# A change to a kernel

A Trainium2 kernel in raw Bass. Each change is traced through the code before it is run; then its result is given, and at the end why.

## The inputs

From the reference program:

~~~python
kernel_name = 'mk_pixart_resid_d2_seqx_r2_9dcc82'
~~~

The reference program's inputs, by name, type and shape:

~~~text
x: float32 [4, 2048, 512]
ctx_1024: float32 [4, 154, 512]
condB_tau: float32 [4]
fside_BxS2_0: float32 [4, 154]
L0_xcond_Wq: float32 [512, 512]
L0_xcond_bq: float32 [512]
L0_xcond_Wk: float32 [512, 512]
L0_xcond_bk: float32 [512]
L0_xcond_Wv: float32 [512, 512]
L0_xcond_bv: float32 [512]
L0_xcond_Wo: float32 [512, 512]
L0_xcond_bo: float32 [512]
L0_ffn_gate_weight: float32 [32, 512]
L0_ffn_gate_up_proj: float32 [32, 768, 512]
L0_ffn_down_proj: float32 [32, 512, 384]
L1_xcond_Wq: float32 [512, 512]
L1_xcond_bq: float32 [512]
L1_xcond_Wk: float32 [512, 512]
L1_xcond_bk: float32 [512]
L1_xcond_Wv: float32 [512, 512]
L1_xcond_bv: float32 [512]
L1_xcond_Wo: float32 [512, 512]
L1_xcond_bo: float32 [512]
L1_ffn_routing_token: float32 [512]
L1_ffn_light_gamma: float32 [512]
L1_ffn_light_w1: float32 [512, 256]
L1_ffn_light_b1: float32 [256]
L1_ffn_light_w2: float32 [256, 512]
L1_ffn_light_b2: float32 [512]
L1_ffn_heavy_gamma: float32 [512]
L1_ffn_heavy_w1: float32 [512, 2048]
L1_ffn_heavy_b1: float32 [2048]
L1_ffn_heavy_w2: float32 [2048, 512]
L1_ffn_heavy_b2: float32 [512]
~~~

## The kernel

This version passes the check below. Parts that the changes do not touch are left out, as marked.

~~~python
from contextlib import ExitStack
import math
import concourse.bass as bass
from concourse import mybir
F32 = mybir.dt.float32
F32R = mybir.dt.float32r
BF16 = mybir.dt.bfloat16
I32 = mybir.dt.int32
ALU = mybir.AluOpType
ACT = mybir.ActivationFunctionType
AX = mybir.AxisListType.X
P = 128
B, SEQ, D = 4, 2048, 512
# ... lines 14 to 25 left out
E, F, CAP, TOPK = 32, 384, 512, 8
FC = F // P
CC = CAP // P
# ... lines 29 to 31 left out
LIGHT, HEAVY = 256, 2048
HC = HEAVY // P
XW = D + E
XS = D + 4
# ... lines 36 to 38 left out
class Sems:
    def __init__(self, nc, ctx, tag, names):
        self.by = {n: nc.alloc_semaphore(f"{tag}_{n}") for n in names.split()}
        def give_back():
            nc.clear_and_free_semaphores(list(self.by.values()))
            nc.all_engine_barrier()
        ctx.callback(give_back)
    def __getitem__(self, name):
        return self.by[name]
# ... lines 48 to 53 left out
def rows(dram, group, width=None):
    v = dram[bass.ds(group * GTOK, GTOK), 0:width] if width else dram[bass.ds(group * GTOK, GTOK), :]
    return v.rearrange("(s p) d -> p s d", p=P)
def constants(nc, ctx, c):
    c["ident"] = ctx.enter_context(nc.sbuf_tensor("ident", [P, P], F32))
    c["ps"] = ctx.enter_context(nc.psum_tensor("ps", [P, 8, 512], F32))
    with ExitStack() as own:
        s = Sems(nc, own, "cst", "zero")
# ... lines 62 to 68 left out
def reached(engine, sem, value):
    if not (isinstance(value, int) and value <= 0):
        engine.wait_ge(sem, value)
def kv_tables(nc, ctx, tag):
    def sb(name, shape, dt=F32):
        return ctx.enter_context(nc.sbuf_tensor(f"{tag}_{name}", shape, dt))
# ... lines 75 to 80 left out
    k["high"], k["low"] = (sb(f"k_{part}", [P, B, GROUPS, KEYS], F32R) for part in ("high", "low"))
# ... lines 82 to 93 left out
def store_keys(sp, scr, l, k, half, s):
    two = slice(2 * half, 2 * half + 2)
    for h in range(HG):
        r = slice(DK * h, DK * (h + 1))
        for at, rows_of in ((0, k["high"]), (DK, k["high"]), (2 * DK, k["low"])):
# ... lines 99 to 131 left out
def key_value_phase(nc, a, scr, c):
    with ExitStack() as ctx:
        def sb(name, shape, dt=F32):
            return ctx.enter_context(nc.sbuf_tensor(f"kv_{name}", shape, dt))
        k = kv_tables(nc, ctx, "kv")
        delta = sb("delta", [P, B, KEYS])
        dhigh, dlow = (sb(f"delta_{part}", [P, B, KEYS], F32R) for part in ("high", "low"))
        zero = sb("zero", [TROWS, D])
        ps = c["ps"]
        s = Sems(nc, ctx, "kv", "zeroed ctx_in wk_in wv_in tau_in delta_in tail scaled dscaled dhigh dlow kf khigh matmul "
                              "evacuated cleared stored")
        block = ctx.enter_context(nc.Block())
# ... lines 144 to 175 left out
        def _(dve):
            dve.memset(zero[:], 0.0).then_inc(s["zeroed"], 1)
            dve.wait_ge(s["tau_in"], 32)
            dve.tensor_scalar(k["tau"][:], k["tau"][:], 1.0 / math.sqrt(DK), None, ALU.mult).then_inc(s["scaled"], 1)
            dve.wait_ge(s["scaled"], 1)
            for j in range(KV_JOBS):
                bank = j % 8
                if j == 8:
                    dve.wait_ge(s["delta_in"], 16)
                    dve.tensor_scalar(delta[:], delta[:], 1.0 / math.sqrt(DK), None, ALU.mult).then_inc(s["dscaled"], 1)
# ... lines 186 to 188 left out
                    dve.tensor_tensor(dlow[:], delta[:], dhigh[:].bitcast(F32), ALU.subtract).then_inc(s["dlow"], 1)
                    dve.wait_ge(s["wv_in"], 32)
                dve.wait_ge(s["matmul"], j + 1)
                if j < 8:
                    n, half = j % 4, j // 4
                    two = slice(2 * half, 2 * half + 2)
                    for b in (2 * half, 2 * half + 1):
                        dve.tensor_scalar(k["kf"][:, j % 2, b % 2, :], ps[:, bank, (b % 2) * KEYS:(b % 2 + 1) * KEYS],
                                          k["bk"][:, n:n + 1], k["tau"][:, b:b + 1], ALU.add, ALU.mult).then_inc(s["kf"], 1)
# ... lines 198 to 200 left out
                    op = dve.tensor_tensor(k["low"][:, two, n, :], k["kf"][:, j % 2],
                                           k["high"][:, two, n, :].bitcast(F32), ALU.subtract)
# ... lines 203 to 207 left out
def token_phase(nc, l, a, scr, c, x_in, x_rows):
    gate = l == 0
    with ExitStack() as ctx:
        def sb(name, shape, dt=F32):
            return ctx.enter_context(nc.sbuf_tensor(f"t{l}_{name}", shape, dt))
        wq = [sb(f"wq_{part}", [P, DC, D], F32R) for part in ("high", "low")]
        wo = [sb(f"wo_{part}", [P, DC, D], F32R) for part in ("high", "low")]
# ... lines 215 to 218 left out
        xnT = [sb(f"xnT_{part}", [P, DC, D], F32R) for part in ("high", "low")]
        oT = [sb(f"oT_{part}", [P, 6, D], F32R) for part in ("high", "low")]
        qhigh, qlow = (sb(f"q_{part}", [P, 2, D], F32R) for part in ("high", "low"))
# ... lines 222 to 240 left out
        ps = c["ps"]
        s = Sems(nc, ctx, f"t{l}",
# ... lines 243 to 247 left out
        block = ctx.enter_context(nc.Block())
# ... lines 249 to 420 left out
        def _(pool):
# ... lines 422 to 432 left out
            def weight_low(w, raw, k, name):
                pool.tensor_tensor(w[1][:, k, :], raw[:, k, 0:D], w[0][:, k, :].bitcast(F32),
                                   ALU.subtract).then_inc(s[name], 1)
            def query_low(j, n):
                pool.wait_ge(s["q_high"], DC * j + n + 1)
                pool.tensor_tensor(qlow[:, n % 2, :], qT[:, n % 2, :], qhigh[:, n % 2, :].bitcast(F32),
                                   ALU.subtract).then_inc(s["q_low"], 1)
            def normalize(i, v):
                reached(pool, s["inv"], UNITS * i + v + 1)
                p = pr[:, v % 4]
                pool.tensor_tensor(p, p, inv[:, v, :].unsqueeze(1).to_broadcast([P, KEYS, HG]),
                                   ALU.mult).then_inc(s["normed"], 1)
# ... lines 445 to 482 left out
        def _(dve):
            def statistics(which, kind, n, src, tiles):
                for t in tiles:
                    dve.bn_stats(stat[:, which, t, :], src[:, t, :]).then_inc(s[kind + "_stats"], 1)
                if TG - 1 not in tiles:
# ... lines 488 to 492 left out
            def normed(which, kind, n, src, dst, done, tiles):
                dve.wait_ge(s[kind + "_rstd"], n + 1)
                for t in tiles:
                    dve.tensor_scalar(dst[:, t, 0:D], src[:, t, :], mv[:, which, t, 0:1],
                                      rstd[:, which, t:t + 1], ALU.subtract, ALU.mult).then_inc(s[done], 1)
# ... lines 498 to 528 left out
            def x_low(j, k):
                dve.wait_ge(s["xnT_high"], DC * j + k + 1)
                dve.tensor_tensor(xnT[1][:, k, :], ps[:, T_BANK, :], xnT[0][:, k, :].bitcast(F32),
                                  ALU.subtract).then_inc(s["xnT_low"], 1)
            def o_low(i, par, g):
                dve.wait_ge(s["oT_high"], GROUPS * i + g + 1)
                k = o_slot(par, g)
                dve.tensor_tensor(oT[1][:, k, :], ps[:, B_BANK, :], oT[0][:, k, :].bitcast(F32),
                                  ALU.subtract).then_inc(s["oT_out"], 1)
# ... lines 538 to 542 left out
            def logits(j):
# ... lines 544 to 552 left out
                dve.tensor_copy(c["logits"][:, bass.ds(j * TG * E, TG * E)],
                                logit[:].rearrange("p t e -> p (t e)"))
                dve.wait_ge(s["top"], j + 1)
                dve.tensor_copy(c["top8"][:, bass.ds(j * TG * TOPK, TG * TOPK)],
                                top[:].rearrange("p t k -> p (t k)")).then_inc(s["side_out"], 1)
            def dot(j, t):
                reached(dve, s["dot"], TG * j + t)
                dve.tensor_tensor_reduce(out=junk[:], in0=z[:, t, 0:D], in1=rt[:], scale=1.0,
                                         scalar=0.0, op0=ALU.mult, op1=ALU.add,
                                         accum_out=score[:, t:t + 1]).then_inc(s["dot"], 1)
            def turn(i, par, prev2, prev, cur, nxt, nxt2, before, batch):
# ... lines 564 to 566 left out
                for at in range(2 * UNITS):
# ... lines 568 to 616 left out
                    if prev2 and not gate:
# ... lines 618 to 621 left out
                        if at == SSQ:
                            dve.wait_ge(s["ssq"], TG * (i - 1))
                            dve.tensor_scalar(ssq[:], ssq[:], 1e-24, 1.0 / D, ALU.max, ALU.mult).then_inc(s["ssq_c"], 1)
                        if at == SCO:
                            dve.wait_ge(s["dot"], TG * (i - 1))
                            dve.tensor_copy(z[:, :, D], score[:]).then_inc(s["score"], 1)
                            dve.tensor_copy(c["scores"][:, bass.ds(j * TG, TG)], score[:])
            unrolled(turn)
        @block.scalar
        def _(act):
# ... lines 632 to 665 left out
            def scaled(j, tiles):
                act.wait_ge(s["rn"], j + 1)
                for t in tiles:
                    act.mul(z[:, t, 0:D], z[:, t, 0:D], rn[:, t:t + 1]).then_inc(s["z"], 1)
            def weight_high(w, raw, k, name):
                act.copy(w[0][:, k, :], raw[:, k, 0:D]).then_inc(s[name], 1)
            def turn(i, par, prev2, prev, cur, nxt, nxt2, before, batch):
# ... lines 673 to 679 left out
                for at in range(2 * UNITS):
# ... lines 681 to 683 left out
                    if at % 2 and cur:
                        act.wait_ge(s["negmax"], UNITS * i + u + 1)
                        reached(act, s["p_mm"], UNITS * i + u - 3)
                        for n in range(HG):
                            h = (n + SHARED[u % 2]) % HG
                            col = BASE[u % 2] + h * APART
                            op = act.activation(pr[:, u % 4, :, h], flat[:, col:col + KEYS], ACT.Exp,
# ... lines 691 to 716 left out
                    if not gate and prev2:
                        if at == SCALE[0]:
                            act.wait_ge(s["dot"], TG * (i - 1))
                        for t in range(TG):
                            if at == SCALE[t]:
                                scaled(j, (t,))
# ... lines 723 to 876 left out
def expert_slots_phase(nc, a, scr, c):
    BIG = 65536.0
    HB = 4
    with ExitStack() as ctx:
        def sb(name, shape, dt=F32):
            return ctx.enter_context(nc.sbuf_tensor(f"r_{name}", shape, dt))
        k = kv_tables(nc, ctx, "r_kv")
# ... lines 884 to 895 left out
        ps = c["ps"]
        s = Sems(nc, ctx, "r", "ctx_in wk_in wv_in tau_in tail scaled kf khigh matmul evacuated lowered valued stored "
                               "made shifted exped step weights selected stepped count_mm counted0 counted1 based parted "
                               "falls_mm tabled put")
        block = ctx.enter_context(nc.Block())
# ... lines 901 to 922 left out
        def _(pool):
# ... lines 924 to 947 left out
            for j in range(8):
# ... lines 949 to 951 left out
                pool.tensor_tensor(k["low"][:, two, n, :], k["kf"][:, j % 4], k["high"][:, two, n, :].bitcast(F32),
                                   ALU.subtract).then_inc(s["lowered"], 1)
        @block.scalar
        def _(act):
            act.wait_ge(s["shifted"], 1)
            act.activation(prob[:], prob[:], ACT.Exp).then_inc(s["exped"], 1)
            act.activation(edge[:], edge[:], ACT.Exp).then_inc(s["exped"], 1)
# ... lines 959 to 961 left out
            act.mul(k["tau"][:], k["tau"][:], 1.0 / math.sqrt(DK)).then_inc(s["scaled"], 1)
            act.wait_ge(s["scaled"], 1)
            for b in range(B):
                act.mul(bkt[:, :, b], k["bk"][:], k["tau"][:, b:b + 1]).then_inc(s["scaled"], 1)
            act.wait_ge(s["scaled"], 1 + B)
            for j in range(8):
# ... lines 968 to 971 left out
                for b in (2 * half, 2 * half + 1):
                    op = act.activation(k["kf"][:, j % 4, b % 2, :], ps[:, j % HB, (b % 2) * KEYS:(b % 2 + 1) * KEYS],
                                        ACT.Identity, scale=k["tau"][:, b:b + 1], bias=bkt[:, n, b:b + 1])
# ... lines 975 to 985 left out
        def _(dve):
# ... lines 987 to 1000 left out
            link(dve.tensor_tensor(edge[:], top8[:, :, TOPK - 1], top8[:, :, 0], ALU.subtract))
            dve.tensor_tensor(prob[:], logits, top8[:, :, 0].unsqueeze(2).to_broadcast([P, NT, E]),
                              ALU.subtract).then_inc(s["shifted"], 1)
# ... lines 1004 to 1008 left out
            link(dve.tensor_tensor(prob[:], prob[:], by_tile(rz), ALU.mult))
            link(dve.tensor_tensor(edge[:], edge[:], rz[:], ALU.mult))
# ... lines 1011 to 1013 left out
            link(dve.tensor_scalar(need[:], z[:], -1.0, float(TOPK), ALU.mult, ALU.add))
            link(dve.tensor_tensor_scan(run[:].rearrange("p t e -> p (t e)"),
                                        restart[:].rearrange("p t e -> p (t e)"),
                                        eq[:].rearrange("p t e -> p (t e)"), 0.0, ALU.mult, ALU.add))
            link(dve.tensor_tensor(run[:], run[:], by_tile(need), ALU.is_le))
            link(dve.tensor_tensor(eq[:], run[:], eq[:], ALU.mult))
# ... lines 1020 to 1022 left out
            dve.tensor_tensor(step_up[:, 1:NT, :], sel[:, 1:NT, :], sel[:, 0:NT - 1, :], ALU.subtract).then_inc(s["stepped"], 1)
            link(dve.tensor_tensor(prob[:], prob[:], sel[:], ALU.mult))
# ... lines 1025 to 1029 left out
            dve.tensor_tensor(prob[:], prob[:], by_tile(ws), ALU.mult).then_inc(s["weights"], 1)
# ... lines 1031 to 1046 left out
            dve.tensor_tensor(parts[:, 1, :], base[:], parts[:, 0, :], ALU.subtract).then_inc(s["parted"], 1)
# ... lines 1048 to 1069 left out
def expert_phase(nc, a, scr, c):
    with ExitStack() as ctx:
        def sb(name, shape, dt=F32):
            return ctx.enter_context(nc.sbuf_tensor(f"e_{name}", shape, dt))
# ... lines 1074 to 1077 left out
        wgu = [[sb(f"wgu_{part}{q}", [P, DC, 2 * F], F32R) for part in ("high", "low")] for q in range(2)]
        wd = [[sb(f"wd_{part}{q}", [P, FC, D], F32R) for part in ("high", "low")] for q in range(2)]
# ... lines 1080 to 1082 left out
        xT = [[sb(f"xT_{part}{q}", [P, DC, CAP], F32R) for part in ("high", "low")] for q in range(2)]
# ... lines 1084 to 1087 left out
        hT = [sb(f"hT_{part}", [P, FC, CAP], F32R) for part in ("high", "low")]
        one, tick = sb("one", [P, 1]), sb("tick", [P, 2, CC + 3])
        ps = c["ps"]
        s = Sems(nc, ctx, "e", "ready wgu_in wd_in idx put_idx gathered0 gathered1 scattered x_mm x_high xT weight gu_mm silu "
                               "hot look_mm rel off rel2 off2 le rank row ranked h h_high hT d_mm y wgu_high wgu_low wd_high wd_low")
        block = ctx.enter_context(nc.Block())
# ... lines 1094 to 1102 left out
        def _(sp):
            def load(e):
                gate_up = a["gate_upT"][bass.ds(e * D, D), :].rearrange("(k p) f -> p k f", p=P)
                down = a["downT"][bass.ds(e * F, F), :].rearrange("(k p) d -> p k d", p=P)
# ... lines 1107 to 1117 left out
        def _(pool):
            pool.memset(one[:], 1.0).then_inc(s["ready"], 1)
            pool.wait_ge(s["ready"], 1)
            def stand(q, n):
                pool.tensor_tensor(tick[:, q, n:n + 1], one[:], one[:], ALU.add)
            def gather(e, q, first):
                if not first:
                    pool.wait_ge(s["x_mm"], DC * (e - 1))
                    pool.wait_ge(s["weight"], e - 1)
                pool.wait_ge(s["ranked"], e + 1)
                stand(q, CC)
                pool.tensor_copy(idx[q][:], c["expert_rows"][:, bass.ds(CC * e, CC)]).then_inc(s["idx"], 1)
                pool.wait_ge(s["idx"], e + 1)
                stand(q, CC + 1)
                for n in range(CC):
                    pool.indirect_dma_start(
                        out=xe[q][:, n, :], out_offset=None, in_=scr["xw"][:, :],
                        in_offset=bass.IndirectOffsetOnAxis(ap=idx[q][:, n:n + 1], axis=0),
                    ).then_inc(s[f"gathered{q}"], 16)
            def scatter(e, q):
                reached(pool, s["scattered"], 16 * CC * e)
                stand(q, CC + 2)
                pool.tensor_copy(put_idx[:], c["expert_rows"][:, bass.ds(CC * e, CC)]).then_inc(s["put_idx"], 1)
                pool.wait_ge(s["put_idx"], e + 1)
                for n in range(CC):
                    pool.wait_ge(s["y"], CC * e + n + 1)
                    stand(q, n)
                    pool.indirect_dma_start(
                        out=scr["x1"][:, :], out_offset=bass.IndirectOffsetOnAxis(ap=put_idx[:, n:n + 1], axis=0),
                        in_=y[q][:, n, :], in_offset=None, compute_op=ALU.add).then_inc(s["scattered"], 16)
            def low_weights(e, q):
                reached(pool, s["d_mm"], CC * (e - 1))
                pool.wait_ge(s["wgu_high"], DC * e + DC)
                pool.tensor_tensor(wgu[q][1][:, DC - 1, :], wgu_in[:, DC - 1, :],
                                   wgu[q][0][:, DC - 1, :].bitcast(F32), ALU.subtract).then_inc(s["wgu_low"], 1)
                for f in range(FC):
                    pool.wait_ge(s["wd_high"], FC * e + f + 1)
                    pool.tensor_tensor(wd[q][1][:, f, :], wd_in[:, f, :], wd[q][0][:, f, :].bitcast(F32),
                                       ALU.subtract).then_inc(s["wd_low"], 1)
            gather(0, 0, True)
            low_weights(0, 0)
            gather(1, 1, True)
            def turn(j, first, last, ahead):
                low_weights(2 * j + 1, 1)
                if not last:
                    gather(2 * j + 2, 0, False)
                scatter(2 * j, 0)
                if not last:
                    low_weights(2 * j + 2, 0)
                    gather(2 * j + 3, 1, False)
                scatter(2 * j + 1, 1)
            turns(pool, turn)
            pool.wait_ge(s["scattered"], 16 * CC * E)
        @block.vector
        def _(dve):
            def transposed(e, q, chunks):
                for k in chunks:
                    dve.wait_ge(s["x_mm"], DC * e + k + 1)
                    high_of(dve, xT[q][0][:, k, :], ps[:, 4 + k % 2, :]).then_inc(s["x_high"], 1)
                    dve.wait_ge(s["x_high"], DC * e + k + 1)
                    dve.tensor_tensor(xT[q][1][:, k, :], ps[:, 4 + k % 2, :], xT[q][0][:, k, :].bitcast(F32),
                                      ALU.subtract).then_inc(s["xT"], 1)
            def token_weights(e, q):
                dve.wait_ge(s[f"gathered{q}"], arrivals(e, q) * 16 * CC)
                dve.tensor_scalar(weight[q][:].unsqueeze(2), xe[q][:, :, bass.ds(D + e, 1)], 1.0, None,
                                  ALU.mult).then_inc(s["weight"], 1)
            def split_gate_up(e, q, k):
                reached(dve, s["wgu_in"], 16 * e)
                high_of(dve, wgu[q][0][:, k, :], wgu_in[:, k, :]).then_inc(s["wgu_high"], 1)
                if k < DC - 1:
                    dve.wait_ge(s["wgu_high"], DC * e + k + 1)
                    dve.tensor_tensor(wgu[q][1][:, k, :], wgu_in[:, k, :], wgu[q][0][:, k, :].bitcast(F32),
                                      ALU.subtract).then_inc(s["wgu_low"], 1)
            def split_weights(e, q, step):
                reached(dve, s["d_mm"], CC * (e - 1))
# ... lines 1193 to 1202 left out
            def one_hot(m, q):
                reached(dve, s["look_mm"], m - 1)
                dve.tensor_scalar(ge[q][:], c["slots"][:], c["base"][:, bass.ds(m, 1)], None,
                                  ALU.is_ge).then_inc(s["hot"], 1)
            def ranks(m, bank):
# ... lines 1208 to 1211 left out
                dve.tensor_tensor(four(rel), four(c["slot_no"]), looked[:, :, :, P + 2], ALU.subtract).then_inc(s["rel"], 1)
                dve.tensor_tensor(four(off), four(c["slot_no"]), looked[:, :, :, P + 1], ALU.mult).then_inc(s["off"], 1)
                dve.wait_ge(s["rel"], m + 1)
                dve.tensor_tensor(four(rel), four(rel), looked[:, :, :, P + 3], ALU.subtract).then_inc(s["rel2"], 1)
# ... lines 1216 to 1226 left out
                dve.tensor_copy(c["expert_rows"][:, bass.ds(CC * m, CC)], rank[:]).then_inc(s["ranked"], 1)
# ... lines 1228 to 1238 left out
            def expert(e, q, first, last, ahead):
                for f in range(FC):
# ... lines 1241 to 1243 left out
                    dve.tensor_tensor(h[:], sig[:, (FC * q + f) % 2, :], ps[:, b + 1, :], ALU.mult).then_inc(s["h"], 1)
# ... lines 1245 to 1247 left out
                    dve.tensor_tensor(hT[1][:, f, :], h[:], hT[0][:, f, :].bitcast(F32),
                                      ALU.subtract).then_inc(s["hT"], 1)
# ... lines 1250 to 1266 left out
        def _(act):
            def expert(e, q, first, last):
# ... lines 1269 to 1273 left out
                reached(act, s["scattered"], 16 * CC * (e - 1))
                act.wait_ge(s["weight"], e + 1)
                for n in range(CC):
                    act.wait_ge(s["d_mm"], CC * e + n + 1)
                    act.activation(y[q][:, n, :], ps[:, 6 + n % 2, :], ACT.Copy,
                                   scale=weight[q][:, n:n + 1]).then_inc(s["y"], 1)
# ... lines 1280 to 1284 left out
        def _(pe):
            def transposes(e, q, chunks, start):
                pe.wait_ge(s[f"gathered{q}"], arrivals(e, q) * 16 * CC)
                for k in chunks:
                    if not (start and k < 2):
                        pe.wait_ge(s["xT"], DC * e + k - 1)
# ... lines 1291 to 1293 left out
                    mm.then_inc(s["x_mm"], 1)
            def look_up(m, q, bank):
                pe.wait_ge(s["hot"], m + 1)
                for n in range(CC):
                    at = (n % 2) * LOOK
                    mm = pe.matmul(ps[:, bank + n // 2, at:at + LOOK], ge[q][:, n * P:(n + 1) * P],
                                   c["table"][:, bass.ds(m, 1), :].rearrange("p o w -> p (o w)"), start=True, stop=True)
# ... lines 1301 to 1307 left out
            def expert(e, q, first, last, ahead):
                pe.wait_ge(s["wgu_low"], DC * e + DC)
                pe.wait_ge(s["xT"], DC * e + DC)
                for f in range(FC):
# ... lines 1312 to 1314 left out
                    for part in range(2):
                        for k in range(DC):
                            col = part * F + f * P
                            mm = product(pe, ps[:, b + part, :], [w[:, k, col:col + P] for w in wgu[q]],
                                         [v[:, k, :] for v in xT[q]], k == 0, k == DC - 1)
# ... lines 1320 to 1325 left out
                def down(n, chunks):
# ... lines 1327 to 1333 left out
                    if FC - 1 in chunks:
                        mm.then_inc(s["d_mm"], 1)
# ... lines 1336 to 1340 left out
                if ahead:
                    pe.wait_ge(s["xT"], DC * (e + 2))
# ... lines 1343 to 1348 left out
def mixed_phase(nc, a, scr, c, out):
    LC = LIGHT // P
    R = P // B
    C = SEQ // R
# ... lines 1353 to 1357 left out
    RING = 14
    SIDE = 3
    with ExitStack() as ctx:
        def sb(name, shape, dt=F32):
            return ctx.enter_context(nc.sbuf_tensor(f"l_{name}", shape, dt))
        w1_in, w2_in = sb("w1_in", [P, DC, LIGHT]), sb("w2_in", [P, LC, D])
        w1 = [sb(f"w1_{part}", [P, DC, LIGHT], F32R) for part in ("high", "low")]
        w2 = [sb(f"w2_{part}", [P, LC, D], F32R) for part in ("high", "low")]
        gam, b1, b2 = sb("gam", [P, DC]), sb("b1", [P, LC]), sb("b2", [P, D])
        z, xs = [sb(f"z{q}", [P, TG, XS]) for q in range(2)], [sb(f"xs{q}", [P, TG, D]) for q in range(2)]
        zT = [sb(f"zT_{part}", [P, DC, GTOK], F32R) for part in ("high", "low")]
        h = sb("h", [P, LC, GTOK])
        hT = [sb(f"hT_{part}", [P, LC, GTOK], F32R) for part in ("high", "low")]
        flat = sb("flat", [NT, P])
        sco, sbv, ex, kept = (sb(n, [P, C]) for n in ("sco", "sbv", "ex", "kept"))
        top, smax, na, shift, above, part, cap, lse = (sb(n, [P, 1]) for n in ("top", "smax", "na", "shift", "above",
# ... lines 1374 to 1382 left out
        same, before = sb("same", [P, P]), sb("before", [P, R])
# ... lines 1384 to 1389 left out
        hot = sb("hot", [P, RING, ROUTED], BF16)
        found, rows_f = sb("found", [2 * B, ROUTED]), sb("rows_f", [P, B, CC])
        ps = c["ps"]
        s = Sems(nc, ctx, "l", "w_in w1g w_high w_low z_in0 z_in1 xs_in0 xs_in1 z_mm z_high z_low h_mm h h_high hT "
                               "xb2 y_mm y stored "
                               "made flat_mm flat flat_out s_in step shifted exped capped logged "
                               "na na_mm hot hot_mm found found_mm")
        block = ctx.enter_context(nc.Block())
# ... lines 1398 to 1403 left out
        def _(sp):
# ... lines 1405 to 1419 left out
            sp.dma_start(c["hb2"][:], a["heavy_b2"].partition_broadcast(P)).then_inc(c["hw_in"], 16)
            for n in range(1, NG):
# ... lines 1422 to 1430 left out
                if 3 <= n < 3 + DC:
                    k = n - 3
                    sp.dma_start(c["hw1"][:, k, :], a["heavy_w1"][k * P:(k + 1) * P, :]).then_inc(c["hw_in"], 16)
# ... lines 1434 to 1472 left out
        def _(dve):
# ... lines 1474 to 1479 left out
            def over_rows(columns, out, scale=None, done="step"):
                linked()
                v = wide[:, 0:columns.shape[1], :]
                if scale is None:
                    link(dve.tensor_copy(v, columns.unsqueeze(2).to_broadcast([P, columns.shape[1], R])))
                else:
                    link(dve.tensor_scalar(v[:, 0, :], ones[:], columns, scale, ALU.mult, ALU.mult))
# ... lines 1487 to 1497 left out
            def shifted(i):
                linked()
                reached(dve, s["na"], i)
                link(dve.tensor_scalar(shift[:], na[:], smax[:], None, ALU.min))
                yield
                linked()
                dve.tensor_scalar(sbv[:], sco[:], shift[:], CLIP, ALU.subtract, ALU.min).then_inc(s["shifted"], 1)
                yield
                dve.tensor_scalar(above[:], na[:], shift[:], CLIP, ALU.subtract, ALU.min).then_inc(s["shifted"], 1)
                yield
            def routing():
# ... lines 1509 to 1512 left out
                link(dve.tensor_scalar(wide[:, 0, :], ones[:], top[:], None, ALU.mult))
# ... lines 1514 to 1521 left out
                for i in range(ROUNDS):
                    dve.wait_ge(s["exped"], 2 * i + 2)
                    for n in range(ROUND):
                        linked()
                        link(dve.tensor_scalar(kept[:], ex[:], cap[:], 0.0, ALU.min, ALU.add, accum_out=part[:]))
# ... lines 1527 to 1529 left out
                    dve.tensor_scalar(na[:], lse[:], shift[:], None, ALU.add).then_inc(s["na"], 1)
# ... lines 1531 to 1533 left out
                dve.wait_ge(s["na"], ROUNDS)
                link(dve.tensor_scalar(u[:], sco[:], na[:], -1.0, ALU.subtract, ALU.mult))
# ... lines 1536 to 1540 left out
                for i in range(STEPS):
# ... lines 1542 to 1551 left out
                    link(dve.scalar_tensor_tensor(kind[:], total[:], float(ROUTED), cand[:].bitcast(F32), ALU.is_lt,
                                                  ALU.mult))
# ... lines 1554 to 1569 left out
                link(dve.tensor_scalar(need[:], got1[:], -1.0, float(ROUTED), ALU.mult, ALU.add))
                yield
                link(dve.tensor_tensor_scan(run[:], plain[:], equal[:], 0.0, ALU.mult, ALU.add))
                yield
                for last in range(2):
                    linked()
                    link(dve.tensor_scalar(wide[:, 0, :], ones[:], run[:, C - 1:C], None, ALU.mult))
# ... lines 1577 to 1581 left out
                    link(dve.tensor_tensor(prior[:], wideT[:, 0, :], before[:], ALU.mult))
# ... lines 1583 to 1587 left out
                    if not last:
# ... lines 1589 to 1591 left out
                        link(dve.tensor_tensor(sel[:], sel[:], equal[:], ALU.mult))
# ... lines 1593 to 1597 left out
                        link(dve.tensor_tensor_scan(run[:], plain[:], sel[:], 0.0, ALU.mult, ALU.add))
# ... lines 1599 to 1602 left out
                link(dve.tensor_tensor(pos[:], pos[:], sel[:], ALU.mult))
# ... lines 1604 to 1607 left out
                link(dve.tensor_scalar(vals[:, :, 0:B], batch[:].unsqueeze(1).to_broadcast([P, C, B]), row[:], None,
                                       ALU.mult))
                yield
                link(dve.tensor_tensor(vals[:, :, B:2 * B], batch[:].unsqueeze(1).to_broadcast([P, C, B]),
                                       col[:].unsqueeze(2).to_broadcast([P, C, B]), ALU.mult))
                yield
                dve.wait_ge(s["na_mm"], 1)
                dve.tensor_copy(c["na"][:], ps[:, SIDE, 0:B])
                linked()
                for j in range(C):
                    reached(dve, s["hot_mm"], j - RING + 1)
                    dve.tensor_scalar(hot[:, j % RING, :], slots[:], pos[:, j:j + 1], None,
# ... lines 1620 to 1627 left out
                link(dve.scalar_tensor_tensor(rows_f[:], got[:, 0:B, :], float(C), rows_f[:], ALU.mult, ALU.add))
                linked()
                dve.tensor_copy(c["heavy_rows"][:], rows_f[:])
# ... lines 1631 to 1639 left out
            link(dve.memset(na[:], math.log(SEQ) - LOGK))
# ... lines 1641 to 1650 left out
            for k in range(DC):
                dve.tensor_scalar(w1_in[:, k, :], w1_in[:, k, :], gam[:, k:k + 1], None,
                                  ALU.mult).then_inc(s["w1g"], 1)
            dve.wait_ge(s["w1g"], DC)
            high_of(dve, w1[0][:], w1_in[:]).then_inc(s["w_high"], 1)
            high_of(dve, w2[0][:], w2_in[:]).then_inc(s["w_high"], 1)
            dve.wait_ge(s["w_high"], 2)
            dve.tensor_tensor(w1[1][:], w1_in[:], w1[0][:].bitcast(F32), ALU.subtract).then_inc(s["w_low"], 1)
            dve.tensor_tensor(w2[1][:], w2_in[:], w2[0][:].bitcast(F32), ALU.subtract).then_inc(s["w_low"], 1)
            def z_low(n, k):
# ... lines 1661 to 1663 left out
                dve.tensor_tensor(zT[1][:, k, :], ps[:, (DC * n + k) % 3, :], zT[0][:, k, :].bitcast(F32),
                                  ALU.subtract).then_inc(s["z_low"], 1)
            def split_h(n, f):
                dve.wait_ge(s["h_high"], LC * n + f + 1)
                dve.tensor_tensor(hT[1][:, f, :], h[:, f, :], hT[0][:, f, :].bitcast(F32),
                                  ALU.subtract).then_inc(s["hT"], 1)
# ... lines 1670 to 1708 left out
        def _(act):
# ... lines 1710 to 1715 left out
            def exponentials(i):
                act.wait_ge(s["shifted"], 2 * i + 2)
                act.activation(ex[:], sbv[:], ACT.Exp).then_inc(s["exped"], 1)
                act.activation(cap[:], above[:], ACT.Exp).then_inc(s["exped"], 1)
# ... lines 1720 to 1738 left out
                    logarithm(n)
                if n + 1 < ROUNDS:
                    exponentials(n + 1)
        @block.tensor
        def _(pe):
            pe.transpose(ps[0:NT, SIDE, 0:P], c["scores"][:], c["ident"][:]).then_inc(s["flat_mm"], 1)
            def z_turn(n, k):
                if n == NG:
                    return
                if k == 0:
                    pe.wait_ge(s[f"z_in{n % 2}"], 16 * (n // 2 + 1))
                reached(pe, s["z_low"], DC * n + k - 2)
                for t in range(TG):
                    mm = pe.transpose(ps[:, (DC * n + k) % 3, t * P:(t + 1) * P], z[n % 2][:, t, k * P:(k + 1) * P], c["ident"][:])
                mm.then_inc(s["z_mm"], 1)
            def inner(n, f):
                if f == 0:
                    pe.wait_ge(s["z_low"], DC * (n + 1))
                reached(pe, s["h"], LC * (n - 1) + f + 1)
                for k in range(DC):
                    mm = product(pe, ps[:, 4 + f, :], [w[:, k, f * P:(f + 1) * P] for w in w1],
                                 [v[:, k, :] for v in zT], k == 0, k == DC - 1)
                mm.then_inc(s["h_mm"], 1)
            def outer(n, t, f):
                if f == 0:
                    reached(pe, s["y"], TG * n + t - 1)
                pe.wait_ge(s["hT"], LC * n + f + 1)
                mm = product(pe, ps[:, 6 + t % 2, :], [v[:, f, t * P:(t + 1) * P] for v in hT],
                             [w[:, f, :] for w in w2], f == 0, f == LC - 1)
                if f == LC - 1:
                    mm.then_inc(s["y_mm"], 1)
            def found_rows(first, last):
                for j in range(first, last):
                    pe.wait_ge(s["hot"], j + 1)
                    pe.matmul(ps[0:2 * B, SIDE, :], vals[:, j, :], hot[:, j % RING, :], start=(j == 0),
                              stop=(j == C - 1)).then_inc(s["hot_mm"], 1)
            for k in range(DC):
                z_turn(0, k)
            pe.wait_ge(s["w_low"], 2)
            for n in range(NG):
                inner(n, 0)
                inner(n, 1)
                z_turn(n + 1, 0)
                z_turn(n + 1, 1)
                z_turn(n + 1, 2)
                if n >= 11:
                    found_rows(hots(n), hots(n) + HOTS[0])
                outer(n, 0, 0)
                outer(n, 1, 0)
                z_turn(n + 1, 3)
                outer(n, 0, 1)
                outer(n, 1, 1)
                outer(n, 2, 0)
                outer(n, 3, 0)
                if n >= 11:
                    found_rows(hots(n) + HOTS[0], hots(n + 1))
                outer(n, 2, 1)
                outer(n, 3, 1)
                if n == ROUNDS:
                    pe.wait_ge(s["made"], MADE)
                    pe.wait_ge(s["flat"], 1)
                    pe.wait_ge(s["na"], ROUNDS)
                    for b in range(B):
                        mm = pe.matmul(ps[:, SIDE, b:b + 1], pick[:, b, :], na[:], start=True, stop=True)
                    mm.then_inc(s["na_mm"], 1)
            pe.wait_ge(s["found"], 1)
            for n in range(CC):
                mm = pe.transpose(ps[:, SIDE, P + n * 2 * B:P + (n + 1) * 2 * B], found[:, n * P:(n + 1) * P],
                                  c["ident"][0:2 * B, 0:2 * B])
            mm.then_inc(s["found_mm"], 1)
def heavy_phase(nc, a, scr, c, out):
    RING = 3
    with ExitStack() as ctx:
        def sb(name, shape, dt=F32):
            return ctx.enter_context(nc.sbuf_tensor(f"h_{name}", shape, dt))
        xh = [sb(f"xh{q}", [P, CC, XS]) for q in range(2)]
        xg = sb("xg", [P, CAP])
        xT = [[sb(f"xT_{part}{q}", [P, DC, CAP], F32R) for part in ("high", "low")] for q in range(2)]
        w1 = [sb(f"w1_{part}", [P, RING, DC, P], F32R) for part in ("high", "low")]
        w2 = [sb(f"w2_{part}", [P, RING, D], F32R) for part in ("high", "low")]
# ... lines 1819 to 1855 stand in the diff
        @block.vector
        def _(dve):
            dve.wait_ge(c["hw_in"], 16 * (3 + 2 * DC))
            def split_weights(n):
                f = n % HC
                reached(dve, s["d_mm"], n - RING + 1)
                high_of(dve, w1[0][:, n % RING], c["hw1"][:, :, f * P:(f + 1) * P]).then_inc(s["w_high"], 1)
                high_of(dve, w2[0][:, n % RING, :], c["hw2"][:, f, :]).then_inc(s["w_high"], 1)
                dve.wait_ge(s["w_high"], 2 * n + 2)
                dve.tensor_tensor(w2[1][:, n % RING, :], c["hw2"][:, f, :], w2[0][:, n % RING, :].bitcast(F32),
                                  ALU.subtract).then_inc(s["w2"], 1)
            def transposed(b, k):
                dve.wait_ge(s["x_mm"], DC * b + k + 1)
                reached(dve, s["xT"], DC * b + k)
                dve.tensor_scalar(xg[:], ps[:, 6 + k % 2, :], c["hgam"][:, k:k + 1], None,
                                  ALU.mult).then_inc(s["xg"], 1)
                dve.wait_ge(s["xg"], DC * b + k + 1)
                high_of(dve, xT[b % 2][0][:, k, :], xg[:]).then_inc(s["x_high"], 1)
# ... lines 1874 to 1891 stand in the diff
                    reached(dve, s["d_mm"], n - 1)
                    high_of(dve, hT[0][:, f % 2, :], h[:, f % 2, :]).then_inc(s["h_high"], 1)
                    dve.wait_ge(s["h_high"], n + 1)
                    dve.tensor_tensor(hT[1][:, f % 2, :], h[:, f % 2, :], hT[0][:, f % 2, :].bitcast(F32),
                                      ALU.subtract).then_inc(s["hT"], 1)
                    if n + 2 < HC * B:
# ... lines 1898 to 1926 stand in the diff
            def transposes(b, k):
                pe.wait_ge(s[f"gathered{b % 2}"], 16 * CC * (b // 2 + 1))
                reached(pe, s["xT"], DC * b + k - 1)
                for n in range(CC):
                    mm = pe.transpose(ps[:, 6 + k % 2, n * P:(n + 1) * P], xh[b % 2][:, n, k * P:(k + 1) * P],
                                      c["ident"][:])
                mm.then_inc(s["x_mm"], 1)
            for k in range(DC):
                transposes(0, k)
            def batch(b, j, q):
                def hidden(b, f):
                    if f == 0:
                        pe.wait_ge(s["xT"], DC * b + DC)
                    n = HC * b + f
                    pe.wait_ge(s["w1"], n + 1)
                    reached(pe, s["h"], n - 1)
                    for k in range(DC):
                        mm = product(pe, ps[:, 4 + f % 2, :], [w[:, n % RING, k, :] for w in w1],
                                     [v[:, k, :] for v in xT[b % 2]], k == 0, k == DC - 1)
                    mm.then_inc(s["h_mm"], 1)
                if b == 0:
                    hidden(0, 0)
                for f in range(HC):
                    if f + 1 < HC:
                        hidden(b, f + 1)
                    elif b + 1 < B:
                        hidden(b + 1, 0)
                    if 8 <= f < 8 + DC and b + 1 < B:
                        transposes(b + 1, f - 8)
                    pe.wait_ge(s["hT"], HC * b + f + 1)
                    pe.wait_ge(s["w2"], HC * b + f + 1)
                    for n in range(CC):
                        if f == 0 and b:
                            pe.wait_ge(s["yb"], CC * (b - 1) + n + 1)
                        mm = product(pe, ps[:, n, :], [v[:, f % 2, n * P:(n + 1) * P] for v in hT],
                                     [w[:, (HC * b + f) % RING, :] for w in w2], f == 0, f == HC - 1)
                    mm.then_inc(s["d_mm"], 1)
            turns(pe, batch)
def build(nc, a, out):
    scr = {}
    for l in range(2):
        scr[f"kst{l}"] = nc.dram_tensor(f"kst{l}_dram", (B, KROWS, HEADS * KEYS), F32).ap()
        scr[f"vm{l}"] = nc.dram_tensor(f"vm{l}_dram", (B, P, D), F32).ap()
        scr[f"vt{l}"] = nc.dram_tensor(f"vt{l}_dram", (B, TROWS, D), F32).ap()
    scr["x1"] = nc.dram_tensor("x1_dram", (NTOK + CAP, D), F32).ap()
    scr["xw"] = nc.dram_tensor("xw_dram", (NTOK + CAP, XW), F32).ap()
    scr["xs"] = nc.dram_tensor("xs_dram", (NTOK, XS), F32).ap()
    scr["scores"] = nc.dram_tensor("scores_dram", (NTOK,), F32).ap()
    with ExitStack() as ctx:
        c = {}
        constants(nc, ctx, c)
        key_value_phase(nc, a, scr, c)
        with ExitStack() as part:
            def keep(name, shape, dt=F32):
                c[name] = part.enter_context(nc.sbuf_tensor(f"c_{name}", shape, dt))
            keep("expert_rows", [P, E * CC], I32)
            with ExitStack() as gating:
                c["logits"] = gating.enter_context(nc.sbuf_tensor("c_logits", [P, NT * E], F32))
                c["top8"] = gating.enter_context(nc.sbuf_tensor("c_top8", [P, NT * TOPK], F32))
                token_phase(nc, 0, a, scr, c, a["x"], scr["x1"])
                for name, shape, dt in (("table", [NT + 1, E, LOOK], BF16), ("base", [NT + 1, E], F32),
                                        ("slots", [NT + 1, CAP], F32), ("slot_no", [P, CC], F32),
                                        ("wgu_in", [P, DC, 2 * F], F32), ("wd_in", [P, FC, D], F32)):
                    c[name] = gating.enter_context(nc.sbuf_tensor(f"c_{name}", shape, dt))
                expert_slots_phase(nc, a, scr, c)
                expert_phase(nc, a, scr, c)
        with ExitStack() as part:
            def keep(name, shape, dt=F32):
                c[name] = part.enter_context(nc.sbuf_tensor(f"c_{name}", shape, dt))
            keep("scores", [P, NT])
            token_phase(nc, 1, a, scr, c, scr["x1"], scr["x1"])
            keep("hw1", [P, DC, HEAVY])
            keep("hw2", [P, HC, D])
            keep("hb1", [P, HC])
            keep("hb2", [P, D])
            keep("hgam", [P, DC])
            keep("na", [P, B])
            keep("heavy_rows", [P, B, CC], I32)
            c["hw_in"] = part.enter_context(nc.semaphore("heavy_weights_in"))
            mixed_phase(nc, a, scr, c, out)
            heavy_phase(nc, a, scr, c, out)
def kernel(**inputs):
# ... lines 2009 to 2027 left out
    for n in ("light", "heavy"):
        for m in ("gamma", "w1", "b1", "w2", "b2"):
# ... lines 2030 to 2040 left out
~~~

## The check

Each version is built for the chip and then run in the instruction-level simulator with its race detector on. The run must end, and the outputs must be finite and agree with the reference within bounds. A version can fail by a data race, a semaphore race, a deadlock, NaN or inf, wrong values, a read of memory that it has not written, or a refusal by the build. The simulator fills memory that was never written with NaN and refuses most reads of bytes that still belong to an earlier tile. The race detector takes semaphore waits and drains, with what follows from them, as order. Queue order serves between TensorE's matmuls and transposes, except in the row-tile case below; on another engine it does not order a compute instruction's write after an earlier compute instruction's read, whatever the distance. It also counts as data races, when nothing orders them, two engines on one PSUM bank and 32-partition quadrant, reads included; two matmuls from different row tiles of one tiling mode into one bank and quadrant; and two Pool instructions in which different Q7 cores both read or both write the same 16 partitions, the cores being counted from each operand's start partition. A wait on an engine's compute instruction covers its earlier compute instructions. Most reads of SBUF or PSUM bytes last written under another tensor's name are refused, padding included.

## Change 1, to the kernel above

~~~diff
--- before.py
+++ after.py
@@ -1819,37 +1819,47 @@
         h = sb("h", [P, 2, CAP])
         hT = [sb(f"hT_{part}", [P, 2, CAP], F32R) for part in ("high", "low")]
         y = [sb(f"y{q}", [P, CC, D]) for q in range(2)]
-        val, ex, rest, one = (sb(n, [P, CC]) for n in ("val", "ex", "rest", "one"))
+        val, ex, rest, one = (sb(n, [P, 2, CC]) for n in ("val", "ex", "rest", "one"))
         ps = c["ps"]
-        s = Sems(nc, ctx, "h", "gathered0 gathered1 scattered x_mm xg x_high xT val ex rest one w_high w1 w2 "
+        s = Sems(nc, ctx, "h", "gathered0 gathered1 scattered0 scattered1 x_mm xg x_high xT val ex rest one w_high w1 w2 "
                                "h_mm h h_high hT d_mm yb y")
         block = ctx.enter_context(nc.Block())
         @block.gpsimd
         def _(pool):
-            def gather(b):
+            def gather(b, tiles):
                 if b >= 2:
                     pool.wait_ge(s["x_mm"], DC * (b - 1))
                     pool.wait_ge(s["val"], b - 1)
-                for n in range(CC):
+                for n in tiles:
                     pool.indirect_dma_start(
                         out=xh[b % 2][:, n, :], out_offset=None, in_=scr["xs"][:, :],
                         in_offset=bass.IndirectOffsetOnAxis(ap=c["heavy_rows"][:, b, n:n + 1], axis=0),
                     ).then_inc(s[f"gathered{b % 2}"], 16)
-            gather(0)
+            def low(m):
+                f = m % HC
+                pool.wait_ge(s["w_high"], 2 * m + 1)
+                pool.tensor_tensor(w1[1][:, m % RING], c["hw1"][:, :, f * P:(f + 1) * P],
+                                   w1[0][:, m % RING].bitcast(F32), ALU.subtract).then_inc(s["w1"], 1)
+            def scatter(b, n):
+                pool.wait_ge(s["y"], CC * b + n + 1)
+                pool.indirect_dma_start(
+                    out=out[:, :], out_offset=bass.IndirectOffsetOnAxis(ap=c["heavy_rows"][:, b, n:n + 1], axis=0),
+                    in_=y[b % 2][:, n, :], in_offset=None, compute_op=ALU.add).then_inc(s[f"scattered{b % 2}"], 16)
+            gather(0, range(CC))
+            low(0)
+            low(1)
             for b in range(B):
-                if b + 1 < B:
-                    gather(b + 1)
-                for m in range(HC * b + (2 if b else 0), min(HC * (b + 1) + 2, HC * B)):
-                    f = m % HC
-                    pool.wait_ge(s["w_high"], 2 * m + 1)
-                    pool.tensor_tensor(w1[1][:, m % RING], c["hw1"][:, :, f * P:(f + 1) * P],
-                                       w1[0][:, m % RING].bitcast(F32), ALU.subtract).then_inc(s["w1"], 1)
-                for n in range(CC):
-                    pool.wait_ge(s["y"], CC * b + n + 1)
-                    pool.indirect_dma_start(
-                        out=out[:, :], out_offset=bass.IndirectOffsetOnAxis(ap=c["heavy_rows"][:, b, n:n + 1], axis=0),
-                        in_=y[b % 2][:, n, :], in_offset=None, compute_op=ALU.add).then_inc(s["scattered"], 16)
-            pool.wait_ge(s["scattered"], 16 * CC * B)
+                for f in range(HC):
+                    if HC * b + f + 2 < HC * B:
+                        low(HC * b + f + 2)
+                    if b + 1 < B and f in (1, 2):
+                        gather(b + 1, (2 * f - 2, 2 * f - 1))
+                    if b and 4 <= f < 4 + CC:
+                        scatter(b - 1, f - 4)
+            for n in range(CC):
+                scatter(B - 1, n)
+            pool.wait_ge(s["scattered0"], 16 * CC * (B // 2))
+            pool.wait_ge(s["scattered1"], 16 * CC * (B // 2))
         def turns(engine, body):
             for b in range(B):
                 body(b, b // 2, b % 2)
@@ -1874,18 +1884,23 @@
                 dve.wait_ge(s["x_high"], DC * b + k + 1)
                 dve.tensor_tensor(xT[b % 2][1][:, k, :], xg[:], xT[b % 2][0][:, k, :].bitcast(F32),
                                   ALU.subtract).then_inc(s["xT"], 1)
+            def biased(b, tiles):
+                for n in tiles:
+                    dve.wait_ge(s["yb"], CC * b + n + 1)
+                    dve.scalar_tensor_tensor(y[b % 2][:, n, :], c["hb2"][:], one[:, b % 2, n:n + 1], y[b % 2][:, n, :],
+                                             ALU.mult, ALU.add).then_inc(s["y"], 1)
             split_weights(0)
             split_weights(1)
             for k in range(DC):
                 transposed(0, k)
             def batch(b, j, q):
                 dve.wait_ge(s[f"gathered{q}"], 16 * CC * (j + 1))
-                dve.tensor_scalar(val[:], xh[q][:, :, D], c["na"][:, b:b + 1], 0.0, ALU.subtract,
+                dve.tensor_scalar(val[:, q], xh[q][:, :, D], c["na"][:, b:b + 1], 0.0, ALU.subtract,
                                   ALU.min).then_inc(s["val"], 1)
                 dve.wait_ge(s["ex"], b + 1)
-                dve.tensor_scalar(rest[:], ex[:], -1.0, 1.0, ALU.mult, ALU.add).then_inc(s["rest"], 1)
+                dve.tensor_scalar(rest[:, q], ex[:, q], -1.0, 1.0, ALU.mult, ALU.add).then_inc(s["rest"], 1)
                 dve.wait_ge(s["rest"], b + 1)
-                dve.tensor_tensor(one[:], ex[:], rest[:], ALU.add).then_inc(s["one"], 1)
+                dve.tensor_tensor(one[:, q], ex[:, q], rest[:, q], ALU.add).then_inc(s["one"], 1)
                 for f in range(HC):
                     n = HC * b + f
                     dve.wait_ge(s["h"], n + 1)
@@ -1898,29 +1913,33 @@
                         split_weights(n + 2)
                     if 8 <= f < 8 + DC and b + 1 < B:
                         transposed(b + 1, f - 8)
-                dve.wait_ge(s["d_mm"], HC * (b + 1))
-                reached(dve, s["scattered"], 16 * CC * b)
-                for n in range(CC):
-                    dve.tensor_tensor(y[q][:, n, :], ps[:, n, :], c["hb2"][:], ALU.add).then_inc(s["yb"], 1)
-                for n in range(CC):
-                    dve.wait_ge(s["yb"], CC * b + n + 1)
-                    dve.tensor_scalar(y[q][:, n, :], y[q][:, n, :], one[:, n:n + 1], None,
-                                      ALU.mult).then_inc(s["y"], 1)
+                    if b and f < 2:
+                        biased(b - 1, (2 * f, 2 * f + 1))
             turns(dve, batch)
+            biased(B - 1, range(CC))
         @block.scalar
         def _(act):
             act.wait_ge(c["hw_in"], 16 * (3 + 2 * DC))
+            def scaled(b):
+                act.wait_ge(s["one"], b + 1)
+                act.wait_ge(s["d_mm"], HC * (b + 1))
+                reached(act, s[f"scattered{b % 2}"], 16 * CC * (b // 2))
+                for n in range(CC):
+                    act.activation(y[b % 2][:, n, :], ps[:, n, :], ACT.Copy,
+                                   scale=one[:, b % 2, n:n + 1]).then_inc(s["yb"], 1)
             def batch(b, j, q):
                 act.wait_ge(s["val"], b + 1)
-                reached(act, s["one"], b)
-                act.activation(ex[:], val[:], ACT.Exp).then_inc(s["ex"], 1)
+                act.activation(ex[:, q], val[:, q], ACT.Exp).then_inc(s["ex"], 1)
                 for f in range(HC):
                     n = HC * b + f
                     act.wait_ge(s["h_mm"], n + 1)
                     reached(act, s["hT"], n - 1)
                     act.activation(h[:, f % 2, :], ps[:, 4 + f % 2, :], ACT.Gelu,
                                    bias=c["hb1"][:, f:f + 1]).then_inc(s["h"], 1)
+                    if b and f == 0:
+                        scaled(b - 1)
             turns(act, batch)
+            scaled(B - 1)
         @block.tensor
         def _(pe):
             pe.wait_ge(c["hw_in"], 16 * (3 + 2 * DC))
~~~

### Trace

1. The hunks, in order.
 - `val, ex, rest, one` go from `[P, CC]` to `[P, 2, CC]`. `scattered` becomes `scattered0` and `scattered1`.
 - Pool: `gather` takes tiles, `low` and `scatter` become helpers, and the loop interleaves them by `f`. The final wait becomes two waits.
 - DVE: a `biased` helper is added. `val`, `rest` and `one` use slot `q`. The tail block that read PSUM banks 0 to 3 goes, and its work moves into the next batch at `f < 2`, with a last call after the loop.
 - ACT: a `scaled` helper reads banks 0 to 3 into `y[b % 2]` and increments `yb`. The wait `reached(act, s["one"], b)` goes.

2. Counts on Pool, with B=4, HC=16, CC=4, DC=4. `low(0)` and `low(1)` run first. Batch 0 then gives m=2..17, batch 1 m=18..33, and batch 3 m=50..63, with f=14 and 15 skipped by `HC * b + f + 2 < HC * B`. So each m occurs once, in order, and `w1` increments in order. Gather tiles: f=1 gives (0,1), f=2 gives (2,3). Scatter: f=4..7 gives n=0..3 of batch b-1, and batch 3 follows the loop. All tiles are covered.

3. Do the split gathers keep the `xh` slots and the counts sound? `gather(2, ...)` at b=1 waits `x_mm` >= 4 and `val` >= 1, which cover the transposes and the `val` read of batch 0. Both calls carry the waits. `gathered0` then goes from 64 to 128, and its readers wait for 64 and 128. PE's 64-wait precedes `x_mm` 4 and DVE's precedes `val` 1, so no later increment can meet the earlier waits. That closes.

4. Slots of `val`, `ex`, `rest` and `one`.
 - `val` in slot 0 is rewritten at b=2; ACT's read at b=0 ended before `dve.wait_ge(s["ex"], 1)` passed.
 - `ex` in slot 0 is rewritten by ACT at b=2 after `val` >= 3. That DVE instruction follows `rest` and `one` of batch 0 on the DVE, and a wait covers earlier ones, so the removed `one` wait is not missed.
 - `rest` in slot 0 is rewritten at b=2 after `ex` >= 3, which follows `val` 3 and so the old `one` instruction.
 - `one` in slot 0 is rewritten at b=2. ACT's reads in `scaled(0)` ended before the `yb` waits in `biased(0, ...)`. The DVE's own reads in `biased(0)` precede `rest` of batch 2, and `dve.wait_ge(s["rest"], 3)` covers them.

5. PSUM banks 0 to 3. `scaled(b)` waits `d_mm` >= 16(b+1), so every `down` matmul of batch b is complete. PE's next write of bank n, at f=0 of batch b+1, stands behind `pe.wait_ge(s["yb"], CC * (b - 1) + n + 1)` with its own b. That increment now sits on ACT's read of bank n. While ACT reads bank n+1, PE may write bank n, a different bank. DVE no longer touches banks 0 to 3. The PSUM page of the Trainium skill makes a collision a matter of the same bank and quadrant, and none arises.

6. Order on `y`. ACT writes `y[b % 2][:, n, :]`; `biased` waits `yb` >= 4b+n+1, updates the tile and increments `y`; the scatter waits `y` >= 4b+n+1. ACT's rewrite at b=2 waits `scattered0` >= 64, all four batch-0 scatters; at b=3 it waits `scattered1` >= 64. The final waits are 16*4*2 = 128 each, which matches two batches per parity.

7. Could increments from different batches fill one of these counts? `scattered0` gets batches 0 and 2. Batch 2's scatters need `y` 9 and up, which need `scaled(2)`, which passed 64. So 64 can only mean batch 0 in full. The DMA page of the Trainium skill warns that transfers in flight sharing a semaphore make intermediate values meaningless; only full totals are awaited here.

8. Does the looser scatter order cause a DRAM race on `out`? Scatters of batch 1 may now overlap those of batch 0, where formerly `scattered` ordered them. The DMA page warns that an accumulate beside another access of the same bytes loses additions. The index is `heavy_rows[:, b, n]`, one tile per batch b, so batches would name different tokens. The printed lines keep a separate `b` axis, and the reference groups the tokens by batch through `found` of 2·B rows. Four scatters of one batch were already unordered, so a detector taking the whole tensor as target would meet that there. Distinct rows leave nothing to lose.

9. Deadlock, batch 1 by hand.
 - DVE at f=0 needs `h` 17. PE issues `hidden(1, 0)` in batch 0 at f=15; that needs `xT` 8 (DVE batch 0, f=8..11) and `w1` 17 (Pool batch 0, f=14, after `split_weights(16)` at DVE f=14). PE then does the last `down`, giving `d_mm` 16, from `hT` 16, already made.
 - ACT: `val` 2, `ex`, Gelu for n=16, then `scaled(0)` with `one` 1 and `d_mm` 16. It waits on nothing later.
 - PE: `hidden(1, 1)` needs `h` 16 and `w1` 18 (Pool batch 0, f=15). Then `hT` 17, which DVE gives before `biased(0, (0, 1))`, then `yb` 1..4 from ACT.
 - DVE at f=0: `split_weights(18)` needs `d_mm` 16, then `yb` 2. At f=1 it needs `h` 18; ACT produces this after `scaled(0)`. `split_weights(19)` needs `d_mm` 17, PE's first `down`, which needs only `yb` 4 and `hT` 17. No cycle.
 - Pool at b=1, f=4 waits `y` 1..4, given by DVE at f=0 and 1. `low(22)` precedes that scatter, and PE does not need later weights to let DVE reach f=1.

10. Later batches: `scaled(2)` runs in batch 3 and needs the batch-0 scatters, issued in Pool's batch 1. `scaled(3)` needs batch 1's, issued in Pool's batch 2. Both are issued earlier than Pool's wait on `y` of the awaiting batch. At the end ACT runs `scaled(3)` on `d_mm` 64, DVE `biased(3)`, Pool four scatters. The chain ends.

11. The removed DVE wait `d_mm` >= 16(b+1) also guarded other reuses. `hT` is still guarded by `reached(dve, s["d_mm"], n - 1)`. `xT` of batch b+1 is written from f=8 of batch b, where that wait has already covered all of batch b-1's `hidden` reads. The weight rings keep `reached(dve, s["d_mm"], n - RING + 1)`. All closed.

12. Operands and values. `ACT.Copy` with a `[P, 1]` scale from PSUM is the form in `expert_phase`, and the ScalarE page of the Trainium skill allows pointer scales and PSUM inputs. `scalar_tensor_tensor` takes two SBUF tensors from partition 0 and a `[P, 1]` scalar, all F32, so the cross-quadrant warning on the VectorE page is not met. It gives `hb2 * one + ps * one`, equal to the former `(ps + hb2) * one` up to rounding. `hb2` is ready: DVE waited on `hw_in`. `out` and `in1` are the same elements, in place without a shift. Growth is 64 bytes per partition and one semaphore.

13. Weighing: no wait, count or slot came out wrong. The riskiest new access is ACT's read of banks 0 to 3 during the next batch, closed by PE's per-bank `yb` wait; next is the scatter overlap across batches, resting on distinct rows. The forecast is that the version passes.

Verdict before the run: it passes the check (chance of passing: 88 in 100).

### Result

The version passed the check. It also gave the right result on a Trainium2 chip.

## Why change 1 passed

A near version failed with a semaphore race:

~~~text
SemaphoreRace: Activation (I-30345) waits for semaphore $103 h_scattered >= 128, which can be met by Pool (I-29221) (incremented it to 80), Pool (I-29227) (incremented it to 96), Pool (I-29233) (incremented it to 112), Pool (I-29239) (incremented it to 128) and also by Pool (I-29269) (incremented it to 144), Pool (I-29275) (incremented it to 160), Pool (I-29281) (incremented it to 176), Pool (I-29287) (incremented it to 192): on hardware the wait may pass after either.
~~~

From that version to this one:

~~~diff
--- before.py
+++ after.py
@@ -1822,5 +1822,5 @@
         val, ex, rest, one = (sb(n, [P, 2, CC]) for n in ("val", "ex", "rest", "one"))
         ps = c["ps"]
-        s = Sems(nc, ctx, "h", "gathered0 gathered1 scattered x_mm xg x_high xT val ex rest one w_high w1 w2 "
+        s = Sems(nc, ctx, "h", "gathered0 gathered1 scattered0 scattered1 x_mm xg x_high xT val ex rest one w_high w1 w2 "
                                "h_mm h h_high hT d_mm yb y")
         block = ctx.enter_context(nc.Block())
@@ -1845,5 +1845,5 @@
                 pool.indirect_dma_start(
                     out=out[:, :], out_offset=bass.IndirectOffsetOnAxis(ap=c["heavy_rows"][:, b, n:n + 1], axis=0),
-                    in_=y[b % 2][:, n, :], in_offset=None, compute_op=ALU.add).then_inc(s["scattered"], 16)
+                    in_=y[b % 2][:, n, :], in_offset=None, compute_op=ALU.add).then_inc(s[f"scattered{b % 2}"], 16)
             gather(0, range(CC))
             low(0)
@@ -1859,5 +1859,6 @@
             for n in range(CC):
                 scatter(B - 1, n)
-            pool.wait_ge(s["scattered"], 16 * CC * B)
+            pool.wait_ge(s["scattered0"], 16 * CC * (B // 2))
+            pool.wait_ge(s["scattered1"], 16 * CC * (B // 2))
         def turns(engine, body):
             for b in range(B):
@@ -1923,5 +1924,5 @@
                 act.wait_ge(s["one"], b + 1)
                 act.wait_ge(s["d_mm"], HC * (b + 1))
-                reached(act, s["scattered"], 16 * CC * (b - 1))
+                reached(act, s[f"scattered{b % 2}"], 16 * CC * (b // 2))
                 for n in range(CC):
                     act.activation(y[b % 2][:, n, :], ps[:, n, :], ACT.Copy,
~~~

The easiest place to break is ACT's reuse of a `y` slot. `scaled(3)` overwrites `y[1]` while batch 1's scatters may still be reading it, and the scatters no longer run one batch at a time. In the near version one `scattered` counted all batches, and `scaled(3)` waited for 16·4·2 = 128. Batch 1 raises the count 80 to 128 and batch 2 raises it 144 to 192. Batch 2's scatters need `scaled(2)` and `biased(2)` but nothing of `scaled(3)`, so nothing holds them behind its wait, and nothing holds them behind batch 1's increments either, since `scaled(2)` waited only for 64. The message names exactly this pair of groups.

The deciding rule is in the message and on the DMA page: transfers in flight that share a semaphore can fill each other's count. Whether the near version would overwrite `y` early on a chip was not tested.

Here `s[f"scattered{b % 2}"]` gives each `y` slot its own count, and `scaled(3)` waits `scattered1` >= 64. The only other increments there are batch 3's, which need `y` 13 and up, hence `scaled(3)` past its wait. `scattered0` holds the same way for batches 0 and 2.

In the kernel before the change, DVE's `reached(dve, s["scattered"], 16 * CC * b)` kept all earlier batches' scatters ahead of the next batch's `y` writes.

The trace in hindsight. Step 7 decided it: it asked whether increments of another batch could fill `scattered0` and closed it through `scaled(2)`. It did not spell out `scattered1`, where the near version's message lies, but the same argument carries over.

Step 9 is false where it says PE's first `down` "needs only `yb` 4 and `hT` 17": `pe.wait_ge(s["w2"], HC * b + f + 1)` also asks for `w2` 17. `split_weights(16)` at DVE f=14 supplies it, so the no-cycle finding stands. Its Pool line is loose as well: at f=4 Pool waits only for `y` 1, and `y` 2 to 4 are awaited at f=5 to 7, with a `low` before each.

Step 8 rested on a guess about the reference for distinct rows per batch; the pass shows no race reported there and right values. Its `found` of 2·B rows is a tile of the kernel's `mixed_phase`, not part of the reference, which is not printed.

To carry over. When scatters of successive batches are allowed to overlap, check, for each wait guarding a reused buffer, that every increment of its semaphore which it does not count is ordered after that wait or after the increments that it counts.
